# A change to a kernel

A Trainium2 kernel in raw Bass. Each change is traced through the code before it is run; then its result is given, and at the end why.

## The inputs

From the reference program:

~~~python
kernel_name = 'mk_adaln_d1_jaxref_r8_7e6d00'
_drawn_inputs = setup_inputs
def setup_inputs(seed: int=0):
    np.random.seed(seed)
    _w = jnp.asarray
    def _L0_attn_setup():
        import jax, jax.numpy as jnp
        import numpy as np
        B, S, D = (8, 256, 128)
        EPS = 1e-07
        def _loc_weights(steps):
            idx = jnp.arange(steps)
            location = jnp.abs(idx[None, :] - idx[:, None]).astype(jnp.float32)
            lw = 1.0 / (location + EPS) * (location != 0).astype(jnp.float32)
            return lw
        key = jax.random.key(seed)
        kx, kw = jax.random.split(key)
        x = jax.random.normal(kx, (B, S, D), dtype=jnp.float32)
        limit = float(np.sqrt(6.0 / (D + D)))
        W = jax.random.uniform(kw, (D, D), dtype=jnp.float32, minval=-limit, maxval=limit)
        b = jnp.zeros((D,), dtype=jnp.float32)
        return {'x': x, 'W': W, 'b': b}
    _L0_attn_in = _L0_attn_setup()
    def _L0_ffn_setup():
        import jax, jax.numpy as jnp
        import numpy as np
        D_MODEL, D_FF, N_EXPERTS, TOP_K = (128, 512, 8, 2)
        BATCH, SEQ = (2, 256)
        key = jax.random.key(seed)
        ks = jax.random.split(key, 10)
        s = 0.02
        return {'x': jax.random.normal(ks[0], (BATCH, SEQ, D_MODEL), jnp.float32), 'Wg': jax.random.normal(ks[1], (D_MODEL, N_EXPERTS), jnp.float32) * s, 'W1': jax.random.normal(ks[2], (N_EXPERTS, D_MODEL, D_FF), jnp.float32) * s, 'b1': jnp.zeros((N_EXPERTS, D_FF), jnp.float32), 'W2': jax.random.normal(ks[3], (N_EXPERTS, D_FF, D_MODEL), jnp.float32) * s, 'b2': jnp.zeros((N_EXPERTS, D_MODEL), jnp.float32), 'Ws1': jax.random.normal(ks[4], (D_MODEL, D_FF), jnp.float32) * s, 'bs1': jnp.zeros((D_FF,), jnp.float32), 'Ws2': jax.random.normal(ks[5], (D_FF, D_MODEL), jnp.float32) * s, 'bs2': jnp.zeros((D_MODEL,), jnp.float32)}
    _L0_ffn_in = _L0_ffn_setup()
    _L0_c = _w((lambda *s: np.random.randn(*s).astype(np.float32) * 0.05)(8, 128))
    _L0_wmod = _w((lambda *s: np.random.randn(*s).astype(np.float32) * 0.05)(128, 6 * 128) * 128 ** (-0.5))
    _d = {'L0_attn_x': _L0_attn_in['x'], 'L0_attn_W': _L0_attn_in['W'], 'L0_attn_b': _L0_attn_in['b'], 'L0_ffn_Wg': _L0_ffn_in['Wg'], 'L0_ffn_W1': _L0_ffn_in['W1'], 'L0_ffn_b1': _L0_ffn_in['b1'], 'L0_ffn_W2': _L0_ffn_in['W2'], 'L0_ffn_b2': _L0_ffn_in['b2'], 'L0_ffn_Ws1': _L0_ffn_in['Ws1'], 'L0_ffn_bs1': _L0_ffn_in['bs1'], 'L0_ffn_Ws2': _L0_ffn_in['Ws2'], 'L0_ffn_bs2': _L0_ffn_in['bs2'], 'L0_c': _L0_c, 'L0_wmod': _L0_wmod}
    _x0 = _d['L0_attn_x']
    _d['L0_attn_x'] = jax.random.normal(jax.random.fold_in(jax.random.key(seed), 1), (8, 1024, 128), dtype=_x0.dtype)
    del _x0
    return _d
def setup_inputs(seed=0):
    import zlib
    import numpy as np
    out = dict(_drawn_inputs(seed))
    spreads = {'L0_attn_b': (0.0, 0.8),
     'L0_ffn_b1': (0.0, 0.8),
     'L0_ffn_b2': (0.0, 0.462),
     'L0_ffn_bs1': (0.0, 0.8),
     'L0_ffn_bs2': (0.0, 0.336)}
    factors = {'L0_attn_W': 8.0,
     'L0_ffn_Wg': 2.872,
     'L0_ffn_W1': 5.207,
     'L0_ffn_W2': 4.073,
     'L0_ffn_Ws1': 3.706,
     'L0_ffn_Ws2': 2.849}
    for name, (base, spread) in spreads.items():
        noise = np.random.default_rng([zlib.crc32(name.encode()), seed]).standard_normal(out[name].shape)
        drawn = base * np.exp(spread * noise) if base else spread * noise
        out[name] = jnp.asarray(drawn.astype(out[name].dtype))
    for name, factor in factors.items():
        out[name] = (out[name] * factor).astype(out[name].dtype)
    return out
~~~

## The kernel

This version passes the check below. Parts that the changes do not touch are left out, as marked.

~~~python
from contextlib import ExitStack
import numpy as np
# ... lines 3 to 8 stand in the diff
ACT = mybir.ActivationFunctionType
AX = mybir.AxisListType
P = 128
B, S, D = 8, 1024, 128
G = S // P
T = B * S
E, F = 8, 512
C = F // P
TILE = 512
K = TILE // P
REGION = T + TILE
ROW = D + 2
ROW_TILES = 2 * T // TILE + E - 1
SPARE = E * REGION
X_ROWS = SPARE + TILE
Z_ROWS = 2 * T
NOWHERE = 2 * Z_ROWS
W2_AT, B1_AT, B2_AT = F, F + C * D, F + C * D + C
PACK = B2_AT + D
MOD = 6 * D
EPS_ATT = 1e-7
EPS_LN = 1e-5
SHARED_TILES = T // TILE
FRONT = 8
RING = 3
assert ROW_TILES % RING == 0
class Chain:
    def __init__(self, eng, sem, start):
        self.eng, self.sem, self.start, self.n = eng, sem, start, 0
    def __call__(self, ins, wait=True):
        ins.then_inc(self.sem, 1)
        self.n += 1
        if wait:
            self.eng.wait_ge(self.sem, self.now())
    def now(self):
        return self.start + self.n
def adaln_moe(nc, x, c_t, wmod, w_att, b_att, wg, packs, out):
    with ExitStack() as ctx:
        def sb(name, shape, dt=F32):
            return ctx.enter_context(nc.sbuf_tensor(name, shape, dt))
        def ps(name, shape):
            return ctx.enter_context(nc.psum_tensor(name, shape, F32))
        def sem(name):
            return ctx.enter_context(nc.semaphore(name))
        rows_x = nc.dram_tensor("rows_x", [X_ROWS, ROW], F32).ap()
        rows_z = nc.dram_tensor("rows_z", [Z_ROWS, D], F32).ap()
        ident = sb("ident", [P, P])
        offdiag = sb("offdiag", [P, P])
        before = sb("before", [P, P])
        ones = sb("ones", [P, P])
        lw = sb("lw", [P, (2 * G - 1) * P])
        minus_half = sb("minus_half", [P, B * G])
        expert_no = sb("expert_no", [P, G, E])
        token_no = sb("token_no", [P, G])
        region_at = sb("region_at", [P, E])
        tile_no = sb("tile_no", [P, ROW_TILES, E])
# ... lines 65 to 76 stand in the diff
        h2_t = sb("h2_t", [D, T])
        lw_mask = h2_t[:, 0:(2 * G - 1) * P]
# ... lines 79 to 85 left out
        xhat = sb("xhat", [P, G, D])
        xhat2 = sb("xhat2", [P, G, D])
        res_tmp = sb("res_tmp", [P, G, D])
        silu_b = res_tmp
        half_sign = xhat2
        h_ones = sb("h_ones", [P, 2, G, D + 1])
# ... lines 92 to 102 stand in the diff
        top_i = sb("top_i", [P, G, E], U32)
# ... lines 104 to 108 left out
        carry = sb("carry", [P, E])
        place = sb("place", [P, G, E])
        slot_f = sb("slot_f", [P, 2, G])
        slot = sb("slot", [P, 2, G], I32)
        gap = sb("gap", [P, G])
        gap_e = sb("gap_e", [P, G])
        gap_1 = sb("gap_1", [P, G])
        w_first = sb("w_first", [P, G])
        w_second = sb("w_second", [P, G])
# ... lines 118 to 126 left out
        tile_u = sb("tile_u", [P, ROW_TILES])
        tile_r = sb("tile_r", [P, ROW_TILES])
# ... lines 129 to 136 stand in the diff
        value = ps("value", [P, 3, 512])
        misc = ps("misc", [P, 512])
        yacc = [value[:, 0, :], value[:, 1, :], misc[:, :]]
        xt_ps = value[:, 2, :]
# ... lines 141 to 145 left out
        shared_loaded = sem("shared_loaded")
        const_ready = sem("const_ready")
        const_step = sem("const_step")
        places_passed = sem("places_passed")
# ... lines 150 to 155 stand in the diff
        col_ready = sem("col_ready")
        mod_ps_ready = sem("mod_ps_ready")
        mod_evac = sem("mod_evac")
# ... lines 159 to 171 left out
        score_ready = sem("score_ready")
# ... lines 173 to 184 left out
        ln2_xhat = sem("ln2_xhat")
        ln2_mod_step = sem("ln2_mod_step")
        ln2_h = sem("ln2_h")
        second_rows = sem("second_rows")
        h2t_ps_ready = sem("h2t_ps_ready")
# ... lines 190 to 193 left out
        route_step = sem("route_step")
# ... lines 195 to 199 left out
        carried = sem("carried")
        slots_ready = sem("slots_ready")
        scattered = sem("scattered")
# ... lines 203 to 205 left out
        padded = sem("padded")
# ... lines 207 to 213 stand in the diff
        y_evac = sem("y_evac")
        y_step = sem("y_step")
        y_ready = sem("y_ready")
        y_sent = [sem(f"y_sent{i}") for i in range(RING)]
# ... lines 218 to 224 stand in the diff
        x_v = x.rearrange("(b p g) d -> p b (g d)", b=B, p=P, g=G)
        out_v = out.rearrange("(b p g) d -> b p (g d)", b=B, p=P, g=G)
# ... lines 227 to 233 stand in the diff
                eng.wait_ge(on, count)
        def exists(b):
            return not isinstance(b, int) or 0 <= b < B
# ... lines 237 to 244 left out
        def wait_alone(eng, *waits):
            for on, v in waits:
                if not isinstance(v, int) or v > 0:
                    eng.wait_ge(on, v)
                    eng.sem_inc(places_passed, 1)
        @block.sync
        def _(sp):
# ... lines 252 to 261 left out
            sp.dma_start(rows_x[SPARE:X_ROWS, :].rearrange("(p k) r -> p (k r)", p=P),
                         pad_rows[:, :, :].rearrange("p k r -> p (k r)")).then_inc(padded, 16)
# ... lines 264 to 270 stand in the diff
                             rows_x[bass.ds(r, TILE), :].rearrange("(p k) r -> p (k r)", p=P)).then_inc(x_loaded[par], 16)
                sp.dma_start(w_exp[par][:, :], packs[bass.ds(e, 1), :, :].rearrange("e p n -> (e p) n")).then_inc(w_loaded[par], 16)
# ... lines 273 to 297 left out
        def _(pool):
# ... lines 299 to 348 left out
            def gate_rows(b, par):
                pool.wait_ge(ln1_xhat, b + 1)
                wait(pool, value_step, G * (b - 1))
                h = h_ones[:, par, :, 0:D]
                scale = mod[:, bass.ds(b, 1), 1, :].to_broadcast([P, G, D])
                shift_ = mod[:, bass.ds(b, 1), 0, :].to_broadcast([P, G, D])
                nc.gpsimd.tensor_tensor(h, xhat[:, :, :], scale, ALU.mult).then_inc(gate_step, 1)
                pool.wait_ge(gate_step, b + 1)
                nc.gpsimd.tensor_tensor(h, h, shift_, ALU.add).then_inc(gated, 1)
# ... lines 358 to 362 left out
            def expert_rows(b):
                pool.wait_ge(ln2_xhat, b + 1)
                pool.wait_ge(h2t_ps_ready, 2 * b + 2)
                wait(pool, scattered, 16 * 2 * G * b)
                wait(pool, second_rows, b)
                scale = mod[:, bass.ds(b, 1), 4, :].to_broadcast([P, G, D])
                shift_ = mod[:, bass.ds(b, 1), 3, :].to_broadcast([P, G, D])
# ... lines 370 to 378 stand in the diff
                        nc.gpsimd.indirect_dma_start(rows_x[:, :], bass.IndirectOffsetOnAxis(ap=slot[:, k, g:g + 1], axis=0),
                                                     rows[:, g, :], None).then_inc(scattered, 16)
            def batch(b, par):
# ... lines 382 to 388 left out
                if exists(b - 1):
                    rstd_2(b - 1)
# ... lines 391 to 409 stand in the diff
                    send(RING * i + par, par)
# ... lines 411 to 430 stand in the diff
            act.dma_start(c_sb[:, :], c_t).then_inc(cond_loaded, 16)
            act.dma_start(wmod_sb[:, :], wmod).then_inc(cond_loaded, 16)
# ... lines 433 to 436 left out
            nc.scalar.activation(silu[:, :], c_sb[:, :], ACT.Exp, scale=-1.0).then_inc(silu_exp, 1)
            def modulation(n0, n1):
# ... lines 439 to 445 stand in the diff
                wait_alone(act, (gated, b))
                for g in range(G):
                    at = b * G + g
# ... lines 449 to 464 left out
# ... lines 465 to 475 stand in the diff
                nc.scalar.activation(h2_t[:, bass.ds(b * S, S)], h2_ts[:, :], ACT.Copy).then_inc(h2t_kept, 1)
# ... lines 477 to 479 left out
            def batch(b, par):
# ... lines 481 to 494 stand in the diff
                weights(b, 4)
                if exists(b + 1):
# ... lines 497 to 508 left out
                if exists(b - 1):
# ... lines 510 to 557 stand in the diff
            dve.wait_ge(distance_ready, 1)
            lw_chain(nc.vector.scalar_tensor_tensor(out=lw[:, :], in0=lw_mask[:, :], scalar=-1.0, in1=lw_mask[:, :], op0=ALU.mult, op1=ALU.max))
# ... lines 560 to 586 left out
            nc.vector.tensor_copy(mod_col[:, 0:2, :].rearrange("p m b -> p (m b)"), misc[:, 0:2 * B])
# ... lines 588 to 595 stand in the diff
            shift_1(1, 2)
            def normalise_2(b):
                dve.wait_ge(ln2_rstd, b + 1)
                wait(dve, ln2_h, b)
                for g in range(G):
                    ins = nc.vector.tensor_scalar(xhat2[:, g, :], res[:, bass.ds(b * G + g, 1), :].rearrange("p o d -> p (o d)"),
# ... lines 602 to 607 stand in the diff
                nc.vector.tensor_tensor(prob[:, t % 4, :].rearrange("p (h n) -> p h n", h=2), score[:, 2 * (t % 2):2 * (t % 2) + 2, :],
                                        lw[:, at:at + S].rearrange("p (h n) -> p h n", h=2), ALU.mult).then_inc(score_used, 1)
            def clear_diagonal(b, t):
                dve.wait_ge(exp_done, G * b + t + 1)
                own = prob[:, t % 4, t * P:(t + 1) * P]
                nc.vector.tensor_tensor(own, own, offdiag[:, :], ALU.mult).then_inc(prob_ready, 1)
# ... lines 614 to 627 left out
            def choose(b):
# ... lines 629 to 650 left out
                ins.then_inc(chosen_ready, 1)
                assert step.n == CHOOSE, step.n
            def take_ranks(b):
                dve.wait_ge(rank_ps_ready, b + 1)
# ... lines 655 to 661 stand in the diff
                step(nc.vector.tensor_tensor(hot_1[:, :, :], hot_1[:, :, :], place[:, :, :], ALU.mult), wait=False)
                step(nc.vector.tensor_tensor(hot_2[:, :, :], hot_2[:, :, :], place[:, :, :], ALU.mult))
                step(nc.vector.tensor_reduce(slot_f[:, 0, :], hot_1[:, :, :], AX.X, ALU.add), wait=False)
                step(nc.vector.tensor_reduce(slot_f[:, 1, :], hot_2[:, :, :], AX.X, ALU.add))
                dve.wait_ge(gap_exp, b + 1)
                step(nc.vector.tensor_scalar(gap_1[:, :], gap_e[:, :], 1.0, None, ALU.add))
                step(nc.vector.reciprocal(w_first[:, :], gap_1[:, :]))
# ... lines 669 to 681 stand in the diff
                if exists(b - 2):
# ... lines 683 to 707 left out
                for t in range(5, G):
                    weigh(b, t)
                    clear_diagonal(b, t - 1)
                    if isinstance(b, int) and b == 0 and t < G - 1:
# ... lines 712 to 720 stand in the diff
# ... lines 721 to 723 left out
            def shared(n):
                par, half = n % 2, n % 2
                dve.wait_ge(down_ready, n + 1)
                step = Chain(dve, y_step, 2 * n)
                bias = w_shared[:, B2_AT:PACK].rearrange("p (o d) -> p o d", o=1).to_broadcast([P, K, D])
                step(nc.vector.tensor_tensor(tile_y[par][:, :, :], yacc[par].rearrange("p (k d) -> p k d", k=K), bias, ALU.add))
                gate = mod[:, n // 2:n // 2 + 1, 5, :].to_broadcast([P, K, D])
# ... lines 731 to 742 stand in the diff
            step(nc.vector.tensor_tensor(count[:, :], misc[:, 0:E], region_at[:, :], ALU.subtract))
# ... lines 744 to 762 left out
# ... lines 763 to 802 stand in the diff
            pe.wait_ge(silu_ready, 1)
# ... lines 804 to 820 stand in the diff
# ... lines 821 to 824 left out
                misc_rows(xhat, half).then_inc(ht_ps_ready, 1)
# ... lines 826 to 839 left out
            def values(b, par, t):
# ... lines 841 to 844 left out
                for s in range(G):
                    c0 = (s % 3) * (D + 1)
# ... lines 847 to 857 stand in the diff
                    ins = nc.tensor.matmul(misc[:, g * E:(g + 1) * E], h2_ts[:, g * P:(g + 1) * P], wg_sb[:, :], start=True, stop=True)
                ins.then_inc(logits_ps_ready, 1)
            def ranks(b):
                pe.wait_ge(chosen_ready, b + 1)
                nc.tensor.matmul(misc[:, 0:E], before[:, :], earlier[:, G, :], start=True, stop=False)
                nc.tensor.matmul(misc[:, 0:E], ones[:, :], carry[:, :], start=False, stop=True).then_inc(rank_ps_ready, 1)
            def batch(b, par):
                scores(b, par, 0)
                if exists(b - 1):
# ... lines 867 to 880 stand in the diff
# ... lines 881 to 908 left out
# ... lines 909 to 919 stand in the diff
                for c in range(C):
                    pe.wait_ge(hidden_ready, C * n + c + 1)
# ... lines 922 to 925 left out
                ins.then_inc(down_ready, 1)
            pe.wait_ge(h2t_kept, FRONT // 2)
# ... lines 928 to 969 stand in the diff
                expert_up(j, i, par)
                if not last:
                    transpose_rows(j + 1, i + (par + 1) // RING, (par + 1) % RING)
                down(FRONT + j, w_exp[par], par)
# ... lines 974 to 979 left out
# ... lines 980 to 986 stand in the diff
# ... lines 987 to 1005 left out
~~~

## The check

Each version is built for the chip and then run in the instruction-level simulator with its race detector on. The run must end, and the outputs must be finite and agree with the reference within bounds. A version can fail by a data race, a semaphore race, a deadlock, NaN or inf, wrong values, a read of memory that it has not written, or a refusal by the build. The simulator fills memory that was never written with NaN and refuses most reads of bytes that still belong to an earlier tile.

## Change 1, to the kernel above

~~~diff
--- before.py
+++ after.py
@@ -3,6 +3,7 @@
 import concourse.bass as bass
 from concourse import mybir
 F32 = mybir.dt.float32
+F32R = mybir.dt.float32r
 I32 = mybir.dt.int32
 U32 = mybir.dt.uint32
 ALU = mybir.AluOpType
@@ -65,12 +66,12 @@
         pad_rows = sb("pad_rows", [P, K, ROW])
         c_sb = sb("c_sb", [P, B])
         silu = sb("silu", [P, B])
-        wmod_sb = sb("wmod_sb", [P, MOD])
         watt_sb = sb("watt_sb", [D, D])
         batt_sb = sb("batt_sb", [D, 1])
         wg_sb = sb("wg_sb", [D, E])
         w_shared = sb("w_shared", [P, PACK])
         w_exp = [sb(f"w_exp{i}", [P, PACK]) for i in range(RING)]
+        wmod_sb = w_exp[0][:, 0:MOD]
         mod = sb("mod", [P, B, 6, D])
         mod_col = sb("mod_col", [D, 4, B])
         res = sb("res", [P, B * G, D])
@@ -92,11 +93,14 @@
         work = sb("work", [P, RING * C * TILE])
         prob = work[:, 0:4 * S].rearrange("p (t s) -> p t s", t=4)
         h_t = [work[:, 4 * S:5 * S], work[:, 5 * S:6 * S]]
-        q_t = [sb(f"q_t{i}", [D, S]) for i in range(2)]
+        q_both = sb("q_both", [D, 2 * S])
+        q_t = [q_both[:, i * S:(i + 1) * S] for i in range(2)]
         den = sb("den", [P, G])
         rden = sb("rden", [P, G])
         row_1 = sb("row_1", [P, G, ROW])
         row_2 = sb("row_2", [P, G, ROW])
+        last_1 = work[:, 4 * S:4 * S + G * ROW].rearrange("p (g r) -> p g r", g=G)
+        last_2 = q_both[:, 0:G * ROW].rearrange("p (g r) -> p g r", g=G)
         h2_ts = sb("h2_ts", [D, S])
         logits = sb("logits", [P, G, E])
         top_v = sb("top_v", [P, G, E])
@@ -129,8 +133,12 @@
         table_e = sb("table_e", [P, ROW_TILES], I32)
         table_r = sb("table_r", [P, ROW_TILES], I32)
         pad_at = sb("pad_at", [P, E], I32)
-        tile_x = [sb(f"tile_x{i}", [P, K, ROW]) for i in range(RING)]
-        tile_xt = res_tmp[:, 0:K, :].rearrange("p k d -> p (k d)")
+        tile_x = [lw[:, i * K * ROW:(i + 1) * K * ROW].rearrange("p (k r) -> p k r", k=K) for i in range(RING)]
+        tags = [sb(f"tags{i}", [P, K, 2]) for i in range(RING)]
+        xt_hi = sb("xt_hi", [D, TILE], F32R)
+        xt_lo = sb("xt_lo", [D, TILE], F32R)
+        w1_hi = sb("w1_hi", [D, F], F32R)
+        w1_lo = sb("w1_lo", [D, F], F32R)
         hidden = [work[:, i * C * TILE:(i + 1) * C * TILE].rearrange("p (c n) -> p c n", c=C) for i in range(RING)]
         tile_y = [sb(f"tile_y{i}", [P, K, D]) for i in range(RING)]
         score = ps("score", [P, 4, 512])
@@ -150,6 +158,7 @@
         distance_ready = sem("distance_ready")
         silu_step = sem("silu_step")
         lw_step = sem("lw_step")
+        last_step = sem("last_step")
         silu_exp = sem("silu_exp")
         silu_ready = sem("silu_ready")
         col_ps_ready = sem("col_ps_ready")
@@ -207,7 +216,11 @@
         x_loaded = [sem(f"x_loaded{i}") for i in range(RING)]
         w_loaded = [sem(f"w_loaded{i}") for i in range(RING)]
         xt_ps_ready = sem("xt_ps_ready")
-        xt_ready = sem("xt_ready")
+        x_hi_ready = sem("x_hi_ready")
+        x_split = sem("x_split")
+        w_hi_ready = sem("w_hi_ready")
+        w_split = sem("w_split")
+        tagged = sem("tagged")
         up_ready = sem("up_ready")
         hidden_ready = sem("hidden_ready")
         down_ready = sem("down_ready")
@@ -218,7 +231,7 @@
         z_loaded = [sem(f"z_loaded{i}") for i in range(2)]
         fin_step = sem("fin_step")
         fin_ready = sem("fin_ready")
-        front_loaded = sem("front_loaded")
+        front_loaded = [sem(f"front_loaded{i}") for i in range(2)]
         front_step = sem("front_step")
         front_stored = sem("front_stored")
         stored = sem("stored")
@@ -227,7 +240,8 @@
         z_v = rows_z.rearrange("(k b p g) d -> k b p (g d)", k=2, b=B, p=P, g=G)
         ROUTE, CHOOSE = 25, 13
         z_half = [[hidden[2][:, 2 * i + k, :] for k in range(2)] for i in range(2)]
-        z_front = [xhat[:, :, :], xhat2[:, :, :]]
+        z_front = [[xhat[:, :, :].rearrange("p g d -> p (g d)"), xhat2[:, :, :].rearrange("p g d -> p (g d)")],
+                   [r[:, :, :].rearrange("p g r -> p (g r)")[:, 0:G * D] for r in (row_1, row_2)]]
         block = ctx.enter_context(nc.Block())
         def wait(eng, on, count):
             if not isinstance(count, int) or count > 0:
@@ -264,7 +278,7 @@
             sp.wait_ge(padded, 16 * (E + 1))
             def load_tile(j, i, par, first):
                 if not first:
-                    wait_alone(sp, (y_sent[par], 16 * K * i), (y_evac, FRONT + j - RING + 1))
+                    wait_alone(sp, (tagged, j - RING + 1), (y_evac, FRONT + j - RING + 1))
                 e = sp.value_load(table_e[0:1, bass.ds(j, 1)], min_val=0, max_val=E - 1)
                 r = sp.value_load(table_r[0:1, bass.ds(j, 1)], min_val=0, max_val=SPARE)
                 sp.dma_start(tile_x[par][:, :, :].rearrange("p k r -> p (k r)"),
@@ -370,9 +384,9 @@
                 nc.gpsimd.tensor_tensor(xhat2[:, :, :], xhat2[:, :, :], scale, ALU.mult).then_inc(ln2_mod_step, 1)
                 pool.wait_ge(ln2_mod_step, b + 1)
                 nc.gpsimd.tensor_tensor(row_1[:, :, 0:D], xhat2[:, :, :], shift_, ALU.add).then_inc(ln2_h, 1)
-            def scatter(b):
+            def scatter(b, both_rows=(row_1, row_2)):
                 wait_alone(pool, (slots_ready, b + 1))
-                for k, rows in enumerate((row_1, row_2)):
+                for k, rows in enumerate(both_rows):
                     if k == 1:
                         wait_alone(pool, (second_rows, b + 1))
                     for g in range(G):
@@ -391,19 +405,19 @@
                 if exists(b - 2):
                     scatter(b - 2)
             rstd_1(0, 1)
+            done = modulation(0, 1, 0)
+            gate_rows(0, 0)
             rstd_1(1, 2)
-            done = modulation(0, 2, 0)
-            gate_rows(0, 0)
+            done = modulation(1, 2, done)
             batches(pool, batch)
             expert_rows(B - 2)
             rstd_2(B - 1)
             scatter(B - 2)
-            expert_rows(B - 1)
-            scatter(B - 1)
+            scatter(B - 1, (last_1, last_2))
             def send(j, par):
                 wait_alone(pool, (y_ready, j + 1))
                 for k in range(K):
-                    nc.gpsimd.indirect_dma_start(rows_z[:, :], bass.IndirectOffsetOnAxis(ap=tile_x[par][:, k, D:D + 1].bitcast(I32), axis=0),
+                    nc.gpsimd.indirect_dma_start(rows_z[:, :], bass.IndirectOffsetOnAxis(ap=tags[par][:, k, 0:1].bitcast(I32), axis=0),
                                                  tile_y[par][:, k, :], None, bounds_check=Z_ROWS - 1, oob_is_err=False).then_inc(y_sent[par], 16)
             with pool.Fori(0, ROW_TILES // RING) as i:
                 for par in range(RING):
@@ -411,20 +425,29 @@
             for par in range(RING):
                 pool.wait_ge(y_sent[par], 16 * K * (ROW_TILES // RING))
             pool.wait_ge(y_evac, FRONT)
-            with pool.Fori(0, FRONT // 2) as b:
+            def load_front(b, par):
                 for k in range(2):
-                    nc.gpsimd.dma_start(z_front[k].rearrange("p g d -> p (g d)"),
-                                        z_v[k, bass.ds(b, 1), :, :].rearrange("b p n -> (b p) n")).then_inc(front_loaded, 16)
-                pool.wait_ge(front_loaded, 32 * (b + 1))
+                    nc.gpsimd.dma_start(z_front[par][k], z_v[k, bass.ds(b, 1), :, :].rearrange("b p n -> (b p) n")).then_inc(front_loaded[par], 16)
+            def combine_front(b, i, par):
+                pool.wait_ge(front_loaded[par], 32 * (i + 1))
                 step = Chain(pool, front_step, 3 * b)
                 gate = mod[:, bass.ds(b, 1), 5, :].to_broadcast([P, G, D])
                 r = res[:, bass.ds(b * G, G), :]
-                step(nc.gpsimd.tensor_tensor(z_front[0], z_front[0], z_front[1], ALU.add))
-                step(nc.gpsimd.tensor_tensor(z_front[0], z_front[0], gate, ALU.mult))
-                step(nc.gpsimd.tensor_tensor(r, r, z_front[0], ALU.add), wait=False)
+                z0, z1 = (z.rearrange("p (g d) -> p g d", d=D) for z in z_front[par])
+                step(nc.gpsimd.tensor_tensor(z0, z0, z1, ALU.add))
+                step(nc.gpsimd.tensor_tensor(z0, z0, gate, ALU.mult))
+                step(nc.gpsimd.tensor_tensor(r, r, z0, ALU.add), wait=False)
                 wait_alone(pool, (front_step, step.now()))
                 nc.gpsimd.dma_start(out_v[bass.ds(b, 1), :, :].rearrange("b p n -> (b p) n"),
                                     r.rearrange("p g d -> p (g d)")).then_inc(front_stored, 16)
+            for b in range(2):
+                load_front(b, b)
+            with pool.Fori(0, FRONT // 4 - 1) as i:
+                for par in range(2):
+                    combine_front(2 * i + par, i, par)
+                    load_front(2 * i + par + 2, par)
+            for par in range(2):
+                combine_front(FRONT // 2 - 2 + par, FRONT // 4 - 1, par)
             pool.wait_ge(front_stored, 16 * (FRONT // 2))
         @block.scalar
         def _(act):
@@ -439,7 +462,7 @@
                 for n in range(n0, n1):
                     act.wait_ge(mod_ps_ready, n + 1)
                     nc.scalar.activation(mod[:, n // 2, 3 * (n % 2):3 * (n % 2) + 3, :].rearrange("p m d -> p (m d)"),
-                                         score[:, n % 4, 0:MOD // 2], ACT.Copy).then_inc(mod_evac, 1)
+                                         value[:, n % 3, 0:MOD // 2], ACT.Copy).then_inc(mod_evac, 1)
             def normalise(b):
                 act.wait_ge(ln1_ready, b + 1)
                 wait(act, ht_ps_ready, 2 * b)
@@ -465,11 +488,11 @@
             def second_copy(b):
                 act.wait_ge(ln2_h, b + 1)
                 nc.scalar.activation(row_2[:, :, 0:D], row_1[:, :, 0:D], ACT.Copy).then_inc(second_rows, 1)
-            def stage_h2t(b, half):
+            def stage_h2t(b, half, bank=misc[:, :]):
                 wait(act, logits_ps_ready, b)
                 wait(act, h2t_kept, b)
                 wait_alone(act, (h2t_ps_ready, 2 * b + half + 1))
-                nc.scalar.activation(h2_ts[:, half * 512:half * 512 + 512], misc[:, :], ACT.Identity,
+                nc.scalar.activation(h2_ts[:, half * 512:half * 512 + 512], bank, ACT.Identity,
                                      scale=mod_col[:, 3, bass.ds(b, 1)], bias=mod_col[:, 1, bass.ds(b, 1)]).then_inc(h2t_staged, 1)
             def keep_h2t(b):
                 wait_alone(act, (h2t_staged, 2 * b + 2))
@@ -481,14 +504,19 @@
                 weights(b, 0)
                 if isinstance(b, int) and b == 0:
                     normalise(1)
+                    modulation(4, 7)
                 if exists(b - 2):
                     gap_exponent(b - 2)
                 weights(b, 1)
                 if exists(b + 1):
                     transposed(b + 1, 1 - par, 0)
+                if isinstance(b, int) and b == 0:
+                    modulation(7, 10)
                 weights(b, 2)
                 if exists(b + 1):
                     transposed(b + 1, 1 - par, 1)
+                if isinstance(b, int) and b == 0:
+                    modulation(10, 2 * B)
                 weights(b, 3)
                 if exists(b + 1):
                     queries(b + 1, 1 - par, 0)
@@ -510,48 +538,75 @@
                     keep_h2t(b - 1)
                 if isinstance(b, int) and b == 0:
                     normalise(2)
-            modulation(0, 2)
+                    act.wait_ge(shared_loaded, 16)
+                    nc.scalar.activation(w1_hi[:, :], w_shared[:, 0:F], ACT.Copy).then_inc(w_hi_ready, 1)
             act.wait_ge(col_ready, 1)
             normalise(0)
-            modulation(2, 2 * B)
+            modulation(0, 4)
             for half in range(2):
                 transposed(0, 0, half)
             act.wait_ge(small_loaded, 48)
             for half in range(2):
                 queries(0, 0, half)
             batches(act, batch)
+            def split_x(n, src):
+                act.wait_ge(up_ready, C * n)
+                nc.scalar.activation(xt_hi[:, :], src, ACT.Copy).then_inc(x_hi_ready, 1)
+            def split_w(w):
+                nc.scalar.activation(w1_hi[:, :], w[:, 0:F], ACT.Copy).then_inc(w_hi_ready, 1)
             def relu(n, w, par):
                 for c in range(C):
                     act.wait_ge(up_ready, C * n + c + 1)
                     nc.scalar.activation(hidden[par][:, c, :], score[:, c, :], ACT.Relu,
                                          bias=w[:, B1_AT + c:B1_AT + c + 1]).then_inc(hidden_ready, 1)
+            def shared_rows(n):
+                return h2_t[:, n * TILE:(n + 1) * TILE]
+            nc.scalar.activation(xt_hi[:, :], shared_rows(0), ACT.Copy).then_inc(x_hi_ready, 1)
             gap_exponent(B - 2)
             act.wait_ge(value_step, G * B)
-            act.wait_ge(shared_loaded, 16)
             relu(0, w_shared, 0)
-            second_copy(B - 2)
+            split_x(1, shared_rows(1))
             relu(1, w_shared, 1)
             stage_h2t(B - 1, 0)
+            stage_h2t(B - 1, 1, xt_ps)
+            split_x(2, shared_rows(2))
+            keep_h2t(B - 1)
             relu(2, w_shared, 0)
-            stage_h2t(B - 1, 1)
-            keep_h2t(B - 1)
-            relu(3, w_shared, 1)
             gap_exponent(B - 1)
-            for n in range(4, FRONT - 1):
+            for n in range(3, FRONT):
+                split_x(n, shared_rows(n))
                 relu(n, w_shared, n % 2)
-            second_copy(B - 1)
-            relu(FRONT - 1, w_shared, 1)
-            def expert(j, par):
+            def prepare(j, i, par):
+                act.wait_ge(w_loaded[par], 16 * (i + 1))
+                act.wait_ge(up_ready, C * (FRONT + j))
+                split_w(w_exp[par])
                 act.wait_ge(xt_ps_ready, j + 1)
-                act.wait_ge(up_ready, C * (FRONT + j))
-                nc.scalar.activation(tile_xt, xt_ps, ACT.Copy).then_inc(xt_ready, 1)
+                split_x(FRONT + j, xt_ps)
+            def expert(i, par, last=False):
+                j = RING * i + par
                 relu(FRONT + j, w_exp[par], par)
-            with act.Fori(0, ROW_TILES // RING) as i:
+                if not last:
+                    prepare(j + 1, i + (par + 1) // RING, (par + 1) % RING)
+            prepare(0, 0, 0)
+            with act.Fori(0, ROW_TILES // RING - 1) as i:
                 for par in range(RING):
-                    expert(RING * i + par, par)
-            with act.Fori(FRONT // 2, B) as b:
+                    expert(i, par)
+            for par in range(RING):
+                expert(ROW_TILES // RING - 1, par, last=(par == RING - 1))
+            def shared(b, half, last=False):
+                n = ROW_TILES + 2 * b + half
+                relu(n, w_shared, half)
+                if not last:
+                    wait_alone(act, (up_ready, C * (n + 1)))
+                    nc.scalar.activation(xt_hi[:, :], h2_t[:, bass.ds((2 * b + half + 1) * TILE, TILE)], ACT.Copy).then_inc(x_hi_ready, 1)
+            act.wait_ge(up_ready, C * (FRONT + ROW_TILES))
+            split_w(w_shared)
+            split_x(FRONT + ROW_TILES, shared_rows(FRONT))
+            with act.Fori(FRONT // 2, B - 1) as b:
                 for half in range(2):
-                    relu(ROW_TILES + 2 * b + half, w_shared, half)
+                    shared(b, half)
+            for half in range(2):
+                shared(B - 1, half, last=(half == 1))
         @block.vector
         def _(dve):
             lw_chain = Chain(dve, lw_step, 0)
@@ -588,8 +643,13 @@
             nc.vector.tensor_scalar(mod_col[:, 2:4, :].rearrange("p m b -> p (m b)"), misc[:, 2 * B:4 * B], 1.0, None, ALU.add).then_inc(col_ready, 1)
             shift_1(0, 1)
             lw_chain(nc.vector.tensor_scalar(lw[:, :], lw[:, :], EPS_ATT, None, ALU.add))
-            lw_chain(nc.vector.reciprocal(lw[:, :], lw[:, :]))
-            lw_chain(nc.vector.scalar_tensor_tensor(out=lw[:, :], in0=lw_mask[:, :], scalar=0.0, in1=lw[:, :], op0=ALU.not_equal, op1=ALU.mult))
+            def location_weights(t):
+                at = (G - 1 - t) * P
+                col = lw[:, at:(at + S if t == 0 else at + P)]
+                off = lw_mask[:, at:(at + S if t == 0 else at + P)]
+                lw_chain(nc.vector.reciprocal(col, col))
+                lw_chain(nc.vector.scalar_tensor_tensor(out=col, in0=off, scalar=0.0, in1=col, op0=ALU.not_equal, op1=ALU.mult))
+            location_weights(0)
             moments_1(1)
             dve.wait_ge(const_ready, 1)
             nc.vector.memset(den[:, :], 0.0)
@@ -602,6 +662,8 @@
                                                   moments2[:, g, 0:1], rstd2[:, g:g + 1], ALU.subtract, ALU.mult)
                 ins.then_inc(ln2_xhat, 1)
             def weigh(b, t):
+                if isinstance(b, int) and b == 0 and t > 0:
+                    location_weights(t)
                 dve.wait_ge(score_ready, G * b + t + 1)
                 wait(dve, value_step, G * b + t - 3)
                 at = (G - 1 - t) * P
@@ -655,7 +717,8 @@
                 rank = misc[:, 0:E].rearrange("p (o e) -> p o e", o=1).to_broadcast([P, G, E])
                 nc.vector.tensor_tensor(place[:, :, :], earlier[:, 0:G, :], rank, ALU.add).then_inc(rank_used, 1)
                 nc.vector.tensor_tensor(carry[:, :], carry[:, :], earlier[:, G, :], ALU.add).then_inc(carried, 1)
-            def assign(b):
+            def assign(b, both_rows=(row_1, row_2)):
+                first_rows, other_rows = both_rows
                 step = Chain(dve, route_step, ROUTE * b + CHOOSE)
                 dve.wait_ge(rank_used, b + 1)
                 dve.wait_ge(carried, b + 1)
@@ -669,13 +732,19 @@
                 step(nc.vector.tensor_tensor(w_second[:, :], w_first[:, :], gap_e[:, :], ALU.mult))
                 dve.wait_ge(ln2_h, b + 1)
                 step(nc.vector.tensor_copy(slot[:, :, :], slot_f[:, :, :]), wait=False)
-                step(nc.vector.tensor_copy(row_1[:, :, D + 1], w_first[:, :]), wait=False)
-                step(nc.vector.tensor_copy(row_2[:, :, D + 1], w_second[:, :]), wait=False)
-                step(nc.vector.tensor_copy(row_1[:, :, D].bitcast(I32), token_no[:, :]), wait=False)
-                step(nc.vector.tensor_scalar(row_2[:, :, D].bitcast(I32), token_no[:, :], float(T), None, ALU.add))
+                step(nc.vector.tensor_copy(first_rows[:, :, D + 1], w_first[:, :]), wait=False)
+                step(nc.vector.tensor_copy(other_rows[:, :, D + 1], w_second[:, :]), wait=False)
+                step(nc.vector.tensor_copy(first_rows[:, :, D].bitcast(I32), token_no[:, :]), wait=False)
+                step(nc.vector.tensor_scalar(other_rows[:, :, D].bitcast(I32), token_no[:, :], float(T), None, ALU.add))
                 nc.vector.tensor_scalar(token_no[:, :], token_no[:, :], float(S), None, ALU.add).then_inc(slots_ready, 1)
                 dve.wait_ge(slots_ready, b + 1)
                 assert CHOOSE + step.n == ROUTE, step.n
+            def split_x(n, src):
+                dve.wait_ge(x_hi_ready, n + 1)
+                nc.vector.tensor_tensor(xt_lo[:, :], src, xt_hi[:, :].bitcast(F32), ALU.subtract).then_inc(x_split, 1)
+            def split_w(w, m):
+                dve.wait_ge(w_hi_ready, m + 1)
+                nc.vector.tensor_tensor(w1_lo[:, :], w[:, 0:F], w1_hi[:, :].bitcast(F32), ALU.subtract).then_inc(w_split, 1)
             ahead = moments_1
             def batch(b, par):
                 weigh(b, 0)
@@ -712,9 +781,26 @@
                         ahead(t + 1)
                 if isinstance(b, int) and b == 0:
                     shift_1(2, B)
+                    split_w(w_shared, 0)
+                if not exists(b + 1):
+                    clear_diagonal(b, G - 1)
+                    split_x(0, shared_rows(0))
                 if exists(b - 1):
                     choose(b - 1)
-                clear_diagonal(b, G - 1)
+                if exists(b + 1):
+                    clear_diagonal(b, G - 1)
+            def shared_rows(n):
+                return h2_t[:, n * TILE:(n + 1) * TILE]
+            def last_rows():
+                dve.wait_ge(ln2_xhat, B)
+                dve.wait_ge(h2t_ps_ready, 2 * B)
+                dve.wait_ge(score_ready, G * B)
+                step = Chain(dve, last_step, 0)
+                scale = mod[:, B - 1:B, 4, :].to_broadcast([P, G, D])
+                shift_ = mod[:, B - 1:B, 3, :].to_broadcast([P, G, D])
+                step(nc.vector.tensor_tensor(xhat2[:, :, :], xhat2[:, :, :], scale, ALU.mult))
+                nc.vector.tensor_tensor(last_1[:, :, 0:D], xhat2[:, :, :], shift_, ALU.add).then_inc(ln2_h, 1)
+                nc.vector.tensor_tensor(last_2[:, :, 0:D], xhat2[:, :, :], shift_, ALU.add).then_inc(second_rows, 1)
             batches(dve, batch)
             attend(B - 1)
             take_ranks(B - 2)
@@ -731,12 +817,17 @@
                 step(nc.vector.tensor_tensor(tile_y[par][:, :, :], tile_y[par][:, :, :], gate, ALU.mult))
                 r = res[:, (n // 2) * G + K * half:(n // 2) * G + K * half + K, :]
                 nc.vector.tensor_tensor(r, r, tile_y[par][:, :, :], ALU.add).then_inc(y_evac, 1)
+            split_x(1, shared_rows(1))
             shared(0)
+            last_rows()
+            split_x(2, shared_rows(2))
+            choose(B - 1)
             shared(1)
-            choose(B - 1)
+            split_x(3, shared_rows(3))
+            take_ranks(B - 1)
+            assign(B - 1, (last_1, last_2))
             shared(2)
-            take_ranks(B - 1)
-            assign(B - 1)
+            split_x(4, shared_rows(4))
             shared(3)
             dve.wait_ge(total_ps_ready, 1)
             step = Chain(dve, table_step, 0)
@@ -763,40 +854,63 @@
             step(nc.vector.tensor_scalar(table_e[:, :], tile_e[:, :], float(E - 1), None, ALU.min))
             nc.vector.tensor_tensor(pad_at[:, :], count[:, :], region_at[:, :], ALU.add).then_inc(table_ready, 1)
             for n in range(4, FRONT):
+                if n + 1 < FRONT:
+                    split_x(n + 1, shared_rows(n + 1))
                 shared(n)
-            def expert(j, i, par, first=False):
-                dve.wait_ge(down_ready, FRONT + j + 1)
+            def prepare(j, par):
+                split_w(w_exp[par], 1 + j)
+                split_x(FRONT + j, xt_ps)
+            def expert(i, par, first=False, last=False):
+                j = RING * i + par
+                if not last:
+                    prepare(j + 1, (par + 1) % RING)
                 if not first:
                     dve.wait_ge(y_sent[par], 16 * K * i)
+                dve.wait_ge(down_ready, FRONT + j + 1)
                 bias = w_exp[par][:, B2_AT:PACK].rearrange("p (o d) -> p o d", o=1).to_broadcast([P, K, D])
+                nc.vector.tensor_copy(tags[par][:, :, :], tile_x[par][:, :, D:ROW]).then_inc(tagged, 1)
                 nc.vector.tensor_tensor(tile_y[par][:, :, :], yacc[par].rearrange("p (k d) -> p k d", k=K), bias, ALU.add).then_inc(y_evac, 1)
+                dve.wait_ge(tagged, j + 1)
                 dve.wait_ge(y_evac, FRONT + j + 1)
                 for k in range(K):
-                    ins = nc.vector.tensor_scalar(tile_y[par][:, k, :], tile_y[par][:, k, :], tile_x[par][:, k, D + 1:D + 2], None, ALU.mult)
+                    ins = nc.vector.tensor_scalar(tile_y[par][:, k, :], tile_y[par][:, k, :], tags[par][:, k, 1:2], None, ALU.mult)
                 ins.then_inc(y_ready, 1)
-            for j in range(RING):
-                expert(j, 0, j, True)
-            with dve.Fori(1, ROW_TILES // RING) as i:
+            prepare(0, 0)
+            for par in range(RING):
+                expert(0, par, first=True)
+            with dve.Fori(1, ROW_TILES // RING - 1) as i:
                 for par in range(RING):
-                    expert(RING * i + par, i, par)
+                    expert(i, par)
+            for par in range(RING):
+                expert(ROW_TILES // RING - 1, par, last=(par == RING - 1))
             for par in range(2):
                 dve.wait_ge(y_sent[par], 16 * K * (ROW_TILES // RING))
-            with dve.Fori(FRONT // 2, B) as b:
+            def shared_last(b, half, last=False):
+                n = ROW_TILES + 2 * b + half
+                if not last:
+                    dve.wait_ge(x_hi_ready, n + 2)
+                    nc.vector.tensor_tensor(xt_lo[:, :], h2_t[:, bass.ds((2 * b + half + 1) * TILE, TILE)],
+                                            xt_hi[:, :].bitcast(F32), ALU.subtract).then_inc(x_split, 1)
+                dve.wait_ge(down_ready, n + 1)
+                y = tile_y[half][:, :, :]
+                bias = w_shared[:, B2_AT:PACK].rearrange("p (o d) -> p o d", o=1).to_broadcast([P, K, D])
+                nc.vector.tensor_tensor(y, yacc[half].rearrange("p (k d) -> p k d", k=K), bias, ALU.add).then_inc(y_evac, 1)
+                dve.wait_ge(y_evac, n + 1)
+                dve.wait_ge(z_loaded[half], 32 * (b - FRONT // 2 + 1))
+                step = Chain(dve, fin_step, 3 * (2 * b + half - FRONT))
+                for k in range(2):
+                    step(nc.vector.tensor_tensor(y, y, z_half[half][k].rearrange("p (k d) -> p k d", k=K), ALU.add))
+                gate = mod[:, bass.ds(b, 1), 5, :].to_broadcast([P, K, D])
+                step(nc.vector.tensor_tensor(y, y, gate, ALU.mult))
+                r = res[:, bass.ds(b * G + K * half, K), :]
+                nc.vector.tensor_tensor(r, r, y, ALU.add).then_inc(fin_ready, 1)
+            split_w(w_shared, 1 + ROW_TILES)
+            split_x(FRONT + ROW_TILES, shared_rows(FRONT))
+            with dve.Fori(FRONT // 2, B - 1) as b:
                 for half in range(2):
-                    n = ROW_TILES + 2 * b + half
-                    dve.wait_ge(down_ready, n + 1)
-                    y = tile_y[half][:, :, :]
-                    bias = w_shared[:, B2_AT:PACK].rearrange("p (o d) -> p o d", o=1).to_broadcast([P, K, D])
-                    nc.vector.tensor_tensor(y, yacc[half].rearrange("p (k d) -> p k d", k=K), bias, ALU.add).then_inc(y_evac, 1)
-                    dve.wait_ge(y_evac, n + 1)
-                    dve.wait_ge(z_loaded[half], 32 * (b - FRONT // 2 + 1))
-                    step = Chain(dve, fin_step, 3 * (2 * b + half - FRONT))
-                    for k in range(2):
-                        step(nc.vector.tensor_tensor(y, y, z_half[half][k].rearrange("p (k d) -> p k d", k=K), ALU.add))
-                    gate = mod[:, bass.ds(b, 1), 5, :].to_broadcast([P, K, D])
-                    step(nc.vector.tensor_tensor(y, y, gate, ALU.mult))
-                    r = res[:, bass.ds(b * G + K * half, K), :]
-                    nc.vector.tensor_tensor(r, r, y, ALU.add).then_inc(fin_ready, 1)
+                    shared_last(b, half)
+            for half in range(2):
+                shared_last(B - 1, half, last=(half == 1))
         @block.tensor
         def _(pe):
             pe.wait_ge(cond_loaded, 32)
@@ -804,17 +918,19 @@
             for i, m in enumerate((0, 3, 1, 4)):
                 ins = nc.tensor.matmul(misc[:, i * B:(i + 1) * B], wmod_sb[:, m * D:(m + 1) * D], silu[:, :], start=True, stop=True)
             ins.then_inc(col_ps_ready, 1)
-            for n in range(2 * B):
-                if n >= 4:
-                    pe.wait_ge(mod_evac, n - 3)
-                half = (n % 2) * (MOD // 2)
-                nc.tensor.matmul(score[:, n % 4, 0:MOD // 2], silu_b[:, n // 2, :], wmod_sb[:, half:half + MOD // 2],
-                                 start=True, stop=True).then_inc(mod_ps_ready, 1)
+            def modulation(n0, n1):
+                for n in range(n0, n1):
+                    if n >= 3:
+                        pe.wait_ge(mod_evac, n - 2)
+                    half = (n % 2) * (MOD // 2)
+                    nc.tensor.matmul(value[:, n % 3, 0:MOD // 2], silu_b[:, n // 2, :], wmod_sb[:, half:half + MOD // 2],
+                                     start=True, stop=True).then_inc(mod_ps_ready, 1)
+            modulation(0, 4)
             pe.wait_ge(const_ready, 1)
             pe.wait_ge(col_ready, 1)
-            def misc_rows(src, half):
+            def misc_rows(src, half, bank=misc):
                 for k in range(4):
-                    ins = nc.tensor.transpose(misc[:, k * P:(k + 1) * P], src[:, 4 * half + k, :], ident[:, :])
+                    ins = nc.tensor.transpose(bank[:, k * P:(k + 1) * P], src[:, 4 * half + k, :], ident[:, :])
                 return ins
             def transpose_h(b, half):
                 pe.wait_ge(ln1_xhat, b + 1)
@@ -847,11 +963,11 @@
                     ins = nc.tensor.matmul(value[:, s // 3, c0:c0 + D + 1], prob[:, t % 4, s * P:(s + 1) * P], h_ones[:, par, t, :],
                                            start=(t == 0 and s % 3 == 0), stop=(t == G - 1), skip_group_check=True)
                 ins.then_inc(value_step, 1)
-            def transpose_h2(b, half):
+            def transpose_h2(b, half, bank=misc):
                 pe.wait_ge(ln2_xhat, b + 1)
-                if half:
+                if half and bank is misc:
                     pe.wait_ge(h2t_staged, 2 * b + 1)
-                misc_rows(xhat2, half).then_inc(h2t_ps_ready, 1)
+                misc_rows(xhat2, half, bank).then_inc(h2t_ps_ready, 1)
             def gate_logits(b):
                 pe.wait_ge(h2t_staged, 2 * b + 2)
                 for g in range(G):
@@ -867,14 +983,21 @@
                     values(b - 1, 1 - par, G - 2)
                 if exists(b - 2):
                     ranks(b - 2)
+                if isinstance(b, int) and b == 0:
+                    modulation(4, 7)
                 scores(b, par, 1)
                 if exists(b - 1):
                     values(b - 1, 1 - par, G - 1)
+                if isinstance(b, int) and b == 0:
+                    modulation(7, 10)
                 if exists(b + 1):
                     transpose_h(b + 1, 0)
                 scores(b, par, 2)
                 if exists(b + 1):
                     transpose_h(b + 1, 1)
+                if isinstance(b, int) and b == 0:
+                    modulation(10, 2 * B)
+                    pe.wait_ge(mod_evac, 2 * B)
                 scores(b, par, 3)
                 values(b, par, 0)
                 if exists(b + 1):
@@ -909,11 +1032,16 @@
             values(B - 1, 1, G - 2)
             values(B - 1, 1, G - 1)
             ranks(B - 2)
-            def up(n, w, src, first=False):
+            def up(n, m, first=False):
+                pe.wait_ge(w_split, m + 1)
+                pe.wait_ge(x_split, n + 1)
                 for c in range(C):
                     if not first:
                         pe.wait_ge(hidden_ready, C * (n - 1) + c + 1)
-                    nc.tensor.matmul(score[:, c, :], w[:, c * P:(c + 1) * P], src, start=True, stop=True).then_inc(up_ready, 1)
+                    at = slice(c * P, (c + 1) * P)
+                    nc.tensor.matmul(score[:, c, :], w1_lo[:, at], xt_hi[:, :], start=True, stop=False)
+                    nc.tensor.matmul(score[:, c, :], w1_hi[:, at], xt_lo[:, :], start=False, stop=False)
+                    nc.tensor.matmul(score[:, c, :], w1_hi[:, at], xt_hi[:, :], start=False, stop=True).then_inc(up_ready, 1)
             def down(n, w, par, first=False):
                 if not first:
                     pe.wait_ge(y_evac, n - 1)
@@ -928,42 +1056,38 @@
             pe.wait_ge(shared_loaded, 16)
             pe.wait_ge(score_used, G * B)
             def shared_up(n):
-                up(n, w_shared, h2_t[:, n * TILE:(n + 1) * TILE], first=(n == 0))
+                up(n, 0, first=(n == 0))
             def shared_down(n):
                 down(n, w_shared, n % 2, first=(n < 2))
             shared_up(0)
             pe.wait_ge(value_used, B)
             shared_down(0)
             shared_up(1)
-            shared_down(1)
             pe.wait_ge(rank_used, B - 1)
             transpose_h2(B - 1, 0)
+            transpose_h2(B - 1, 1, xt_ps)
+            shared_down(1)
+            gate_logits(B - 1)
             shared_up(2)
-            transpose_h2(B - 1, 1)
             shared_down(2)
-            gate_logits(B - 1)
+            ranks(B - 1)
             shared_up(3)
             shared_down(3)
-            ranks(B - 1)
-            shared_up(4)
-            pe.wait_ge(slots_ready, B)
+            pe.wait_ge(carried, B)
             nc.tensor.matmul(misc[:, 0:E], ones[:, :], carry[:, :], start=True, stop=True).then_inc(total_ps_ready, 1)
-            shared_down(4)
-            for n in range(5, FRONT):
+            for n in range(4, FRONT):
                 shared_up(n)
                 shared_down(n)
             pe.wait_ge(table_ready, 1)
             def transpose_rows(j, i, par, first=False):
                 pe.wait_ge(x_loaded[par], 16 * (i + 1))
                 if not first:
-                    pe.wait_ge(xt_ready, j)
+                    pe.wait_ge(x_split, FRONT + j)
                 for k in range(K):
                     ins = nc.tensor.transpose(xt_ps[:, k * P:(k + 1) * P], tile_x[par][:, k, 0:D], ident[:, :])
                 ins.then_inc(xt_ps_ready, 1)
             def expert_up(j, i, par):
-                pe.wait_ge(xt_ready, j + 1)
-                pe.wait_ge(w_loaded[par], 16 * (i + 1))
-                up(FRONT + j, w_exp[par], tile_xt)
+                up(FRONT + j, 1 + j)
             transpose_rows(0, 0, 0, True)
             def expert(i, par, last=False):
                 j = RING * i + par
@@ -980,7 +1104,7 @@
             with pe.Fori(FRONT // 2, B) as b:
                 for half in range(2):
                     n = ROW_TILES + 2 * b + half
-                    up(n, w_shared, h2_t[:, bass.ds((2 * b + half) * TILE, TILE)])
+                    up(n, 1 + ROW_TILES)
                     down(n, w_shared, half)
 def kernel(**inputs):
     from concourse import bacc
~~~

### Trace

1. The hunks in order.
- `F32R` is added.
- `wmod_sb` becomes a view of `w_exp[0]`.
- `q_t` becomes slices of `q_both`. `last_1` (in `work`) and `last_2` (in `q_both`) appear.
- `tile_x` moves onto `lw`. `tags`, `xt_hi/lo` and `w1_hi/lo` are added.
- Semaphores `last_step`, `x_hi_ready`, `x_split`, `w_hi_ready`, `w_split`, `tagged` are added, and `front_loaded` splits in two.
- `z_front` gets two sets.
- `load_tile` waits on `tagged`.
- Pool: `scatter` takes a row pair, `expert_rows(B - 1)` goes, `send` uses `tags`, and the front combine is double buffered.
- ACT: modulation moves to `value` banks and is spread over batch 0. Both `second_copy` tail calls go, and the splits are added.
- DVE: `location_weights`, splits, `last_rows`, and the new tail and expert loops.
- PE: three-pass `up`, modulation in pieces, and `transpose_h2(B - 1, 1, xt_ps)`.

2. Sizes and space. `PACK` = 512 + 512 + 4 + 128 = 1156, and `MOD` = 768 fits. `lw` holds 15·128 = 1920 floats, and `tile_x` needs 3·4·130 = 1560. `last_1` takes floats 4096..5136 of 6144. `last_2` takes 1040 of 2048. New bytes per partition are 4·2048 + 3·32 = 8288. Freed are 3072 for `wmod_sb` and 3·2080 = 6240 for `tile_x`. The total shrinks by 1024 bytes, so space closes.

3. Can `tile_x` be loaded into `lw` while `weigh` still reads it? `load_tile` reads `table_e`, which DVE writes after `attend(B - 1)`, behind the last `weigh`. Expert loads also need the scattered rows. The wait ahead of `load_tile` on the sync queue is partly left out, but `table_e` has no earlier content worth reading. No fault is shown.

4. `location_weights`: t = 0 covers columns 896..1919. t = 1..7 cover 768 down to 0 in steps of 128. All 1920 columns are done before the `weigh` that reads them. The mask aliases `h2_t`, first written by `keep_h2t(0)`. That follows `ln2_xhat` of batch 0, which DVE raises after batch 0's weights. Closed.

5. Modulation banks: `n % 3` with `pe.wait_ge(mod_evac, n - 2)`. At n = 3, bank 0 needs one evacuation. The last piece is followed by `pe.wait_ge(mod_evac, 2 * B)` before `values(b, par, 0)`. The pieces 0-4, 4-7, 7-10, 10-16 match on PE and ACT. Closed as far as the printed lines go.

6. Does `split_w(w_shared, 0)` in DVE batch 0 block ACT? It waits for `w_hi_ready` 1, raised after `normalise(2)`. That needs `ln1_ready` 3 and `ht_ps_ready` 4. The latter are batch 1's two transposes, issued in PE batch 0. DVE's `ahead` calls come before the split. No cycle is shown.

7. Row buffers of the last two batches. Who writes `row_2` for batch B-2 = 6? `expert_rows(6)` on Pool writes `row_1` and raises `ln2_h`. `row_2[:, :, 0:D]` is written by ACT's `second_copy`, the call carrying `.then_inc(second_rows, 1)`. Before the change the ACT tail held `second_copy(B - 2)` and `second_copy(B - 1)`. The diff deletes both and adds no call to it.

8. Count of `second_rows`. The passing kernel's `scatter(b)` waits `second_rows >= b + 1`, so scatter(7) needs 8. The tail gave two, so the loop gives six, for batches 0..5. That fits the Pool side, where `expert_rows(B - 2)` comes only after `batches(pool, batch)`. The ACT `batch` lines that are left out are unchanged, so the six stay six. The only new increment is in `last_rows`: `nc.vector.tensor_tensor(last_2...).then_inc(second_rows, 1)`. The new total is 6 + 1 = 7.

9. Could the loop's unseen lines already raise a seventh, for batch 6? `second_copy(6)` waits `ln2_h >= 7`. With one copy per batch the old tail call `second_copy(B - 2)` was batch 6's own. A second one in the loop would have been a duplicate giving 9. The printed structure supports six.

10. Run by hand. Pool reaches `scatter(6)`. The k = 0 half goes out, and the k = 1 half waits `second_rows >= 7`. Value 6 does not pass. DVE goes on: `assign(6)`, `split_x(1)`, `shared(0)`, `last_rows()`. `last_rows` needs `ln2_xhat` 8, `h2t_ps_ready` 16 and `score_ready` 64. PE issues both transposes after `shared_up(1)` and `rank_used` 7, which `take_ranks(B - 2)` has given, so it runs and raises `second_rows` to 7. `scatter(6)` then sends `row_2`, whose first 128 columns still hold batch 5, with batch 6's tags: wrong data, but no stop yet.

11. DVE continues with `choose(7)`, `take_ranks(7)`, `assign(7, (last_1, last_2))` and `slots_ready` 8. ACT's `gap_exponent(B - 1)` comes after `relu(2)`, and PE's `shared_up(2)` needs `x_split` 3, which DVE gives before `choose(B - 1)`. No earlier cycle. Pool enters `scatter(B - 1, (last_1, last_2))`, sends `last_1`, then `wait_alone(pool, (second_rows, b + 1))` waits for 8. The value stays at 7, with no instruction left to raise it.

12. Consequence: Pool never reaches `send`, so `y_sent` never rises. From i = 1 DVE's `expert` waits `y_sent[par] >= 16 * K * i`, and the final loops wait on it as well. The program cannot end, on any schedule.

13. Could a race be reported before that? `second_rows` now has ACT and DVE as incrementers. `expert_rows(6)` waits `second_rows` 6 and then raises `ln2_h` 7. `normalise_2(7)` waits for that `ln2_h` before `last_rows`, so ACT's six come before DVE's one. `last_1` and `last_2` overlay `h_t` and `q_t`, and `dve.wait_ge(score_ready, G * B)` orders them after the score matmuls.

14. Remaining places. The F32R operands of `up` are written as F32R by ACT and DVE before `w_split` and `x_split`. `start=True` stands on the first of the three passes only, and the Trainium skill's PSUM page says the first matmul of a group must clear the bits. `xt_hi` rewrites wait `up_ready` C·n, the end of the previous tile's passes. `tags` are copied after `y_sent` of the slot's previous use. Double-buffered `front_loaded` counts 32 per pair and `combine_front` waits 32·(i + 1). Nothing printed fails ahead of step 11.

15. Weighing: the missing `second_copy(B - 2)` gives stale rows and also leaves `second_rows` one short. The stale rows would only show in outputs, which a stuck Pool queue never completes. The hang is certain on every schedule, given six copies in the loop. The forecast is a deadlock at Pool's last scatter.

Verdict before the run: it deadlocks (chance of passing: 4 in 100).

### Result

The version failed with a data race.

~~~text
RaceCondition: Single-core race (core 0)
WRITE(slot) without proper synchronization with prior op READ(slot) that updates scattered to 1552, but this WRITE only waited on scattered >= 1536.
Prior Instruction I-969 :  PL DMACopy out=[dt.float32@rows_x_set:[[130, 70144], [1, 130]]] in=[dt.float32@row_1_set:[[1040, 128], [1, 130]], dt.int32@slot_set:[[16, 128], [1, 1]], R[Pool_last_index_967]] queue=qPoolDynamic mode=Copy oob_is_err=True cce_op=AluOpType.bypass single_packet=False ant_dge_precooked=False  update:S[scattered]+=16
Current Instruction I-3794 : DVE TensorCopy wait:S[ln2_h]>=8 out=[dt.int32@slot_set:[[16, 128], [1, 16]]] in=[dt.float32@slot_f_set:[[16, 128], [1, 16]]]  update:S[route_step]++1
~~~

## Trying a fix

`scattered` grows by 16 * 2 * 8 = 256 a batch: 1536 ends batch 5, and 1552 is the first DMA of `scatter(B - 2)`, which reads `slot`. The DVE TensorCopy into `slot` is in `assign(B - 1)`, behind `ln2_h` 8. Formerly `expert_rows(B - 1)` raised that count after waiting for 1792; its removal lets `last_rows` raise it without that wait. DVE must wait for 1792 directly before `assign(B - 1)`, leaving `last_rows` free of the DMAs.

Steps 7 and 8 also hold: deleting `second_copy(B - 2)` leaves batch 6's `row_2` uncopied and, with likely six copies in the loop, `second_rows` at 7. That call returns, and `last_rows` waits for seven copies, so its own increment cannot stand in for ACT's.

~~~diff
--- before.py
+++ after.py
@@ -566,4 +566,5 @@
             act.wait_ge(value_step, G * B)
             relu(0, w_shared, 0)
+            second_copy(B - 2)
             split_x(1, shared_rows(1))
             relu(1, w_shared, 1)
@@ -795,4 +796,5 @@
                 dve.wait_ge(ln2_xhat, B)
                 dve.wait_ge(h2t_ps_ready, 2 * B)
+                dve.wait_ge(second_rows, B - 1)
                 dve.wait_ge(score_ready, G * B)
                 step = Chain(dve, last_step, 0)
@@ -826,4 +828,5 @@
             split_x(3, shared_rows(3))
             take_ranks(B - 1)
+            dve.wait_ge(scattered, 16 * 2 * G * (B - 1))
             assign(B - 1, (last_1, last_2))
             shared(2)
~~~

The wait for 1792 covers every read of `slot` by `scatter(B - 2)`. ACT can copy batch 6 after `relu(0)`, since `expert_rows(B - 2)` depends on nothing in the DVE tail; then `second_rows` reaches 7, the scatter finishes, and `last_rows` makes it 8. No cycle appears and no space is added. The main risks are a different copy count in the left-out loop and a later race in the overlaid buffers that this early stop hid. Chance of passing: 80 in 100.

The patched version passed the check.

The pass confirms that the three hunks together clear the check; neither the copy nor either wait was tested alone, the copy count in the loop is still a guess, and the patched version was not run on a chip. It cures the fault. DVE stands before the `slot` write of `assign(B - 1)` until all of `scatter(B - 2)` has landed, as it did before the change through `ln2_h` 8. The `second_rows` wait is redundant, since `split_x(1, shared_rows(1))` already follows ACT's restored copy.

## Why change 1 failed

The rule is in the message and, for its first half, on the Trainium skill's DMA page: a DMA has finished only when its full completion count has arrived, and until then, as the message has it, its index operand may still be read. A chip could be harmed: engines run unsynchronised, so batch 6 rows could go to batch 7 places (not run). If the left-out loop makes six copies, the dropped copy breaks a second rule: a count keeps its meaning only if each counted write is still made.

The trace in hindsight. Step 11 walked through `assign(7, (last_1, last_2))` and looked only at the row buffers and `slots_ready`; the `slot` write inside was never held against the DMAs of `scatter(6)`. Step 13 asked about a race but covered only `second_rows`, `last_1` and `last_2`. Step 14's "Nothing printed fails ahead of step 11" is therefore false.

Listing what the eighth `ln2_h` used to imply, against what `last_rows` waits for, would have shown the gap.

The missing `second_copy(B - 2)` of steps 7 to 12 was a sound second suspicion, and the patched version restores it. The hang it predicts was not run. Steps 12 and 15 called it certain on every schedule, and step 14 put nothing ahead of it, yet `assign(7)` executes before `scatter(7)` can stick, so the checker stopped at the race.

To carry over. When a step that raises a semaphore is moved or replaced, list every wait the old step made first, and check each buffer that later code reuses on the strength of that semaphore, DMA index tables included.
